# A change to a kernel

A Trainium2 kernel in raw Bass. Each change is traced through the code before it is run; then its result is given, and at the end why.

## The inputs

From the reference program:

~~~python
kernel_name = 'mk_macaron_d1_jaxref_r8_19df3a'
~~~

The reference program's inputs, by name, type and shape:

~~~text
L0_attn_x: float32 [2, 1024, 256]
L0_attn_Wq: float32 [256, 256]
L0_attn_Wk: float32 [256, 256]
L0_attn_Wv: float32 [256, 256]
L0_attn_Wo: float32 [256, 256]
L0_attn_Wg1: float32 [256, 16]
L0_attn_Wg2: float32 [16, 256]
L0_attn_norm_weight: float32 [256]
L0_ffn_gate_weight: float32 [32, 256]
L0_ffn_w1: float32 [32, 128, 256]
L0_ffn_w2: float32 [32, 256, 128]
L0_ffn_w3: float32 [32, 128, 256]
L0_ffn_sw1: float32 [256, 256]
L0_ffn_sw2: float32 [256, 256]
L0_ffn_sw3: float32 [256, 256]
~~~

## The kernel

This version passes the check below. Parts that the changes do not touch are left out, as marked.

~~~python
import itertools
import numpy as np
import concourse.bass as bass
from concourse import mybir
from contextlib import ExitStack
F32 = mybir.dt.float32
F16 = mybir.dt.float16
I32 = mybir.dt.int32
ALU = mybir.AluOpType
ACT = mybir.ActivationFunctionType
AX = mybir.AxisListType
P = 128
B, N, H = 2, 1024, 256
T = B * N
NT = T // P
KC = H // P
E, I = 32, 128
NG, TOPG, TOPK = 8, 3, 6
EG = E // NG
# ... lines 20 to 22 left out
CH = N // P
# ... lines 24 to 31 left out
WE = KC * 2 * I
WG = EG * WE
RX = 8
# ... lines 35 to 37 left out
EARLY = 2
GONE, DONE = 6, 7
REST = TOPK - EARLY
ADDS = REST + EARLY - 1
# ... lines 42 to 44 left out
KEEP = 28
RO = 4
PADG, PADE = 2 * NG - TOPG, E + 8 - TOPK
TB, KS = 512, SI // P
QKV = 3 * H
SLOT = 48
SPARE = 32
RB = 2
# ... lines 53 to 61 left out
CONST, CONST_W = constant_layout()
OWN, OWN_W = CONST["odd"][0], CONST_W - CONST["odd"][0]
# ... lines 64 to 67 left out
def hold(eng, sem, value, held):
    eng.wait_ge(sem, value)
    eng.sem_inc(held, 1)
class Chain:
    def __init__(self, eng, sem):
        self.eng, self.sem, self.n, self.k = eng, sem, 0, 0
    def __call__(self, ins):
        self.n, self.k = self.n + 1, self.k + 1
        ins.then_inc(self.sem, 1)
        self.eng.wait_ge(self.sem, self.n)
    def loop(self, turns, steps, body, start=0):
        before = self.n
# ... lines 80 to 84 left out
def program(nc, x_in, w13_in, w2_in, gate_in, sw13_in, sw2_in, wqkv_in, wg1_in, wg2_in, wo_in, nw_in,
            const_in, turn_in, out, table, y_table, columns_table):
    ctx = ExitStack()
    with ctx:
        def sb(name, shape, dt=F32):
            return ctx.enter_context(nc.sbuf_tensor(name, shape, dt))
        def sem(name):
            return ctx.enter_context(nc.semaphore(name))
        bank = [ctx.enter_context(nc.psum_tensor(f"bank{i}", [P, 512], F32)) for i in range(8)]
        x = sb("x", [P, NT * H])
        w13, w2 = sb("w13", [P, E * WE]), sb("w2", [P, E * H])
# ... lines 96 to 101 stand in the diff
        ident = c("ident")
        s_c, s_big, s_shared = sem("s_c"), sem("s_big"), sem("s_shared")
        s_held, s_half, s_fill = sem("s_held"), sem("s_half"), sem("s_fill")
        s_again = [sem(f"s_again{n}") for n in range(T // TB)]
        s_rows, s_yst = [sem(f"s_rows{u}") for u in range(RX)], [sem(f"s_yst{u}") for u in range(RY)]
        e_xp, e_in, e_xt, e_h, e_s, e_g, e_gp, e_gt, e_yp, e_y = (
            sem(f"e_{n}") for n in ("xp", "in", "xt", "h", "s", "g", "gp", "gt", "yp", "y"))
        ch, chp = Chain(nc.vector, sem("s_ch")), Chain(nc.gpsimd, sem("s_chp"))
        s_x = [sem(f"s_x{q}") for q in range(4)]
        def load_small(sp):
            sp.dma_start(const[:, :], const_in[:, 0:OWN]).then_inc(s_c, 16)
            sp.dma_start(gate[:, :], gate_in).then_inc(s_c, 16)
# ... lines 114 to 117 left out
        def load_experts(sp):
            for g in range(NG):
                sp.dma_start(w13[:, g * WG:(g + 1) * WG], w13_in[:, g * WG:(g + 1) * WG]).then_inc(s_big, 16)
            for g in range(NG // 2):
                sp.dma_start(w2[:, g * WG:(g + 1) * WG], w2_in[:, g * WG:(g + 1) * WG]).then_inc(s_big, 16)
        N_BIG = NG + NG // 2
        spared = [part[:, i * H:(i + 1) * H] for part, n in ((w13, GONE * WE // H), (w2, GONE)) for i in range(n)]
        s_early = [sem(f"s_early{n}") for n in range(EARLY)]
        def inverse_root(chp, out, value, ready):
            chp(nc.gpsimd.tensor_tensor(out, value, eps_ln[:, :], ALU.add))
            nc.gpsimd.tensor_tensor(out, out, half[:, :], ALU.pow).then_inc(ready, 1)
# ... lines 129 to 135 left out
        def ffn(f):
            with ExitStack() as mem:
                combine, share = (mem.enter_context(nc.sbuf_tensor(f"{n}_{f}", [P, NT * TOPK], dt))
                                  for n, dt in (("combine", I32), ("share", F32)))
                ring, sw13, sw2 = (mem.enter_context(nc.sbuf_tensor(f"{n}_{f}", [P, width], F32)) for n, width in (
                    ("ring", KC * SPAN), ("sw13", KC * 2 * SI), ("sw2", KS * H)))
                if f == 0:
                    at = list(itertools.accumulate([(NB % RR + 1) * P, HEADS * P * B, 4 * H]))
                    area, staged = (ring[:, a:b] for a, b in itertools.pairwise(at))
                    back = [ring[:, b * REST * H:(b + 1) * REST * H] for b in range(RB)]
# ... lines 146 to 156 left out
                else:
                    moe(f, combine, share, ring, None, sw13, sw2)
        def moe(f, combine, share, ring, area, sw13, sw2):
            with ExitStack() as mem:
                def sb(name, shape, dt=F32):
                    return mem.enter_context(nc.sbuf_tensor(f"{name}_{f}", shape, dt))
# ... lines 163 to 173 stand in the diff
                at = list(itertools.accumulate([0, P, 2 * P, P, E, E, E, E, E, E, 6 * NT, NT * 8, W6, W6,
                                                P // 2, P // 2, W6 // 2, W6 // 2]))
                ones, own, most, start, end, few, count, first_row, pad, st, top_slot, *others = (
                    mids[:, a:b] for a, b in itertools.pairwise(at))
                inti, intj = (a.bitcast(I32) for a in others[:2])
                before16, ones16, lo16, hi16 = (a.bitcast(F16) for a in others[2:])
# ... lines 180 to 188 stand in the diff
                    spare = (NB % RR + 1) * P
                    again = [ring[:, SPAN + spare:SPAN + spare + KC * TB], ring[:, 0:KC * TB],
                             *(w13[:, reread + n * KC * TB:reread + (n + 1) * KC * TB] for n in range(2))]
                    at_edge = [part[:, a:a + H] for part, at, n in (
                        (w13, GONE * WE, (DONE - GONE) * WE // H), (w2, GONE * H, DONE - GONE),
                        (ring, spare, (SPAN + EDGE * P - spare) // H),
# ... lines 195 to 212 stand in the diff
                    taken += width
                assert taken <= KC * T
                parts += [work[:, k * TOPK * P // 2:(k + 1) * TOPK * P // 2] for k in range(2 * RO - 5)]
# ... lines 216 to 223 stand in the diff
                s_own, s_which, s_slots, s_known = sem("s_own"), sem("s_which"), sem("s_slots"), sem("s_known")
                s_h, s_si, s_g, s_y, s_yc = (sem(n) for n in ("s_h", "s_si", "s_g", "s_y", "s_yc"))
# ... lines 226 to 234 stand in the diff
                bX, bH, bG, bY = bank[0:2], bank[2:4], bank[4:6], bank[6:8]
                done, read = f * NQ, f * NP
                def v3(ap, k):
                    return ap.rearrange("p (t k) -> p t k", k=k)
                def wide(ap, k):
                    return ap.unsqueeze(2).broadcast_to([P, ap.shape[1], k])
# ... lines 241 to 244 left out
                with nc.Block() as block:
                    @block.sync
                    def _(sp):
                        if f == 0:
                            load_small(sp)
                        sp.dma_start(sw13[:, :], sw13_in).then_inc(s_shared, 16)
# ... lines 251 to 262 stand in the diff
                                columns_table[:, 0:KC * len(LATE) * TB].rearrange("p (k i t) -> p k i t", k=KC, t=TB),
                                xnT[:, :].rearrange("p (k i t) -> p k i t", k=KC, t=TB)[:, :, LATE[0]::2, :]).then_inc(s_st, 16)
                            load_experts(sp)
                            sp.wait_ge(s_big, N_BIG * 16)
                        def store(it, u):
# ... lines 268 to 277 left out
                            sp.sem_inc(s_there, 4)
                        turns = NQ // 2 // RY - 2
                        if f == 0:
                            with sp.Fori(0, FILLS) as it:
                                sp.dma_start(
                                    y_table.rearrange("(p t) h -> p t h", t=ST)[:, bass.ds(it * FILL + ST - FILLS * FILL, FILL), :],
                                    w13[:, 0:FILL * H].rearrange("p (t h) -> p t h", h=H)).then_inc(s_fill, 16)
# ... lines 285 to 301 left out
                        if f == 0:
                            for u in range(RY):
                                sp.wait_ge(s_yst[u], NQ // 2 // RY * 16)
                            sp.sem_inc(s_there, 4)
# ... lines 306 to 308 left out
                        if f == 1:
                            outs = out.rearrange("(q t p) h -> q p t h", q=4, p=P)
                            w = NT * H // 4
                            for q in range(4):
                                sp.wait_ge(s_add, (TOPK - 1) * PAIRS + (q + 1) * PAIRS // 4)
# ... lines 314 to 317 left out
                    def _(pool):
                        if f == 0:
# ... lines 320 to 341 stand in the diff
                            if q >= AHEAD[f]:
                                pool.wait_ge(e_xp, read + q - AHEAD[f] + 1)
                            for a in range(2):
                                t = 2 * q + a
                                pool.indirect_dma_start(
                                    out=rows[q % RX][:, a * H:(a + 1) * H], out_offset=None, in_=table,
                                    in_offset=bass.IndirectOffsetOnAxis(ap=slots[:, t:t + 1], axis=0)
                                ).then_inc(s_rows[q % RX], 16)
# ... lines 350 to 354 left out
                        for n in range(columns):
                            k = TOPK - 1 - n
                            for i in range(NT):
# ... lines 358 to 362 left out
                                if f == 1 and KEEP - NT <= g < KEEP and g % 2 == 0:
                                    pool.wait_ge(e_xp, read + NP - RX + (g - KEEP + NT) // 2 + 1)
                                if g == (KEEP if f else NT):
                                    pool.wait_ge(e_h, done + GONE * NT // 2)
                                    pool.wait_ge(e_yp, done + GONE * NT // 2)
# ... lines 368 to 380 left out
                    def _(act):
                        if f == 0:
                            act.wait_ge(s_half, 1)
                            nc.scalar.activation(start[:, 0:1], half[:, 0:1], ACT.Silu)
                        act.wait_ge(s_c, 32)
# ... lines 386 to 392 stand in the diff
                        def silu(it):
                            act.wait_ge(s_h, it + 1)
# ... lines 395 to 399 left out
                        def exponentials():
                            act.wait_ge(s_d, 1)
                            nc.scalar.activation(wts[:, :], equal[:, :], ACT.Exp).then_inc(s_e, 1)
# ... lines 403 to 412 left out
                        def gate(q, u):
# ... lines 414 to 417 left out
                        def output(q, u, lap):
# ... lines 419 to 422 left out
                            nc.scalar.copy(y[u // 2][:, u % 2 * 2 * H:(u % 2 + 1) * 2 * H], bY[u % 2][:, :]).then_inc(e_y, 1)
# ... lines 424 to 454 left out
                        if f == 1:
                            def scaled(n, a=0, b=PAIRS):
# ... lines 457 to 459 left out
                                for p in range(a, b):
# ... lines 461 to 463 left out
                                    if done_before >= len(bR):
                                        act.wait_ge(s_add, done_before - len(bR) + 1)
# ... lines 466 to 469 left out
                                    last.then_inc(s_scaled, 1)
# ... lines 471 to 483 left out
                    def _(dve):
                        def stats(i):
                            if f == 0 and i % 4 == 0:
                                dve.wait_ge(s_x[i // 4], 16)
                            ch(nc.vector.bn_stats(st[:, 6 * i:6 * i + 6], x[:, i * H:(i + 1) * H]))
                            dve.sem_inc(s_held, 1)
                            nc.vector.bn_aggr(mv[:, 2 * i:2 * i + 2], st[:, 6 * i:6 * i + 6]).then_inc(s_var, 1)
                        def norm(i):
                            if i % 2 == 0:
                                dve.wait_ge(s_rstd, i // 2 + 1)
# ... lines 494 to 502 stand in the diff
                            norm(i)
                            norm(i + 1)
                        lg = bL[:, 0:E16]
                        def found(out, val, n, pad, k):
# ... lines 507 to 511 left out
                            for i in range(NT):
                                last = nc.vector.match_replace(out[:, pad * i:pad * (i + 1)], top[:, 8 * i:8 * i + 8],
                                                               val[:, pad * i:pad * (i + 1)], 3e38)
                            ch(last)
                        def by_group(ap):
# ... lines 517 to 525 stand in the diff
                            v3(val, PADE)[:, :, 0:E].rearrange("p t (g e) -> p t g e", e=EG), by_group(lg),
                            v3(group_out, PADG)[:, :, 0:NG].unsqueeze(3).broadcast_to([P, NT, NG, EG]), ALU.add))
                        found(val_out, val, E, PADE, TOPK)
                        nc.vector.tensor_scalar(by_place(msk16[:, :]), v3(val_out, PADE)[:, :, 0:E].rearrange(
                            "p t (g e) -> p t g e", e=EG), 3e38, None, ALU.is_equal).then_inc(s_chosen, 1)
                        ch(nc.vector.tensor_reduce(red[:, :], v3(lg, E), AX.X, ALU.max))
                        nc.vector.tensor_tensor(by_place(equal[:, :]), by_group(lg), red[:, :].unsqueeze(2).unsqueeze(3)
                                                .broadcast_to([P, NT, NG, EG]), ALU.subtract).then_inc(s_d, 1)
# ... lines 534 to 733 left out
                    def _(pe):
# ... lines 735 to 793 left out
                        def tokens_of_slots(i):
                            pe.wait_ge(s_ohh, i + 1)
                            pe.wait_ge(s_ohs, i + 1)
                            for k in range(TOPK):
                                last = nc.tensor.matmul(
                                    bIdx[:, 0:NB], v3(oh[i % RO], TOPK)[:, :, k], v3(ohh[i % RO], TOPK)[:, 0:NB, k],
# ... lines 800 to 806 stand in the diff
                                logits(i - 1)
                        if f == 0:
# ... lines 809 to 817 left out
                        nc.tensor.matmul(bPos[:, 0:2 * ST], ones[:, 0:P], own[:, 0:2 * ST], start=True, stop=True).then_inc(s_which, 1)
                        pe.wait_ge(s_slots, 1)
                        pe.wait_ge(s_own, 2)
                        nc.tensor.transpose(bIdx[:, 0:P], most[:, :], ident).then_inc(s_which, 1)
# ... lines 822 to 830 left out
                        def transpose_in(q, u, lap):
                            pe.wait_ge(s_rows[u], (f * (NP // RX) + lap + 1) * 32)
# ... lines 833 to 887 left out
                        pe.wait_ge(s_big, (N_BIG + 2 * f) * 16)
# ... lines 889 to 898 left out
                        if f == 0:
                            pe.wait_ge(s_here, 16)
                            pe.wait_ge(e_in, NP)
                            late_products(area, sw13, 0, 0).then_inc(s_h, 1)
# ... lines 903 to 912 left out
        def attention(share, back, back_ok, gather_rows, all_there, shared, area, sw13, sw2, staged, ring):
            with ExitStack() as mem:
                def sb(name, shape, dt=F32):
                    return mem.enter_context(nc.sbuf_tensor(f"{name}_a", shape, dt))
                def pair(name, width, rows=P):
                    return [sb(f"{name}{b}", [rows, width]) for b in range(B)]
                def sem(name):
                    return ctx.enter_context(nc.semaphore(f"a_{name}"))
                st, mv, shift = pair("st", 6), pair("mv", 2), pair("shift", 1)
                power, root = pair("power", HEADS + 1), pair("root", HEADS + 1)
# ... lines 923 to 938 stand in the diff
                zero_ok, own_ok, scaled_ok, wg_ok = sem("zero"), sem("own"), sem("scaled"), sem("wg")
# ... lines 940 to 948 stand in the diff
                late_h, late_si, late_g, late_y, late_yc = shared
                H0, Y0 = len(NOW), 2 * len(NOW)
                def c_(name, a=0, b=None):
                    o, w = CONST[name]
                    return own[:, o - OWN + a:o - OWN + (w if b is None else b)]
# ... lines 954 to 957 left out
                def tile_of(j):
                    return j // B, j % B
                def x_of(j):
                    n, b = tile_of(j)
                    return x[:, (n + b * CH) * H:(n + b * CH + 1) * H]
                def at(stage, j):
# ... lines 964 to 969 stand in the diff
                    return j + 5
                with nc.Block() as block:
                    @block.sync
                    def _(sp):
                        def load_turn(n):
                            sp.dma_start(turn[n % 2][:, :], turn_in[:, n * 4 * H:(n + 1) * 4 * H]).then_inc(turn_ok[n % 2], 16)
                        sp.dma_start(wqkv[:, :], wqkv_in).then_inc(in_ok, 16)
# ... lines 977 to 979 left out
                        sp.dma_start(own[:, :], const_in[:, OWN:]).then_inc(own_ok, 16)
                        for dst, src in ((wo, wo_in), (nw, nw_in)):
# ... lines 982 to 984 left out
                        for n in range(2, CH):
# ... lines 986 to 994 stand in the diff
                            heads(swap[:, :])[:, :, o:o + HD // 2], heads(qk[:, :])[:, :, i:i + HD // 2],
                            heads(turn[n % 2][:, 2 * H:])[:, :, o:o + HD // 2], ALU.mult)
                    @block.gpsimd
                    def _(pool):
                        def swapped(j, b):
                            n = j // B
                            pool.wait_ge(silu_ok, j + 1)
                            pool.wait_ge(turn_ok[n % 2], (n // 2 + 1) * 16)
                            if j:
                                pool.wait_ge(rot_ok, j)
                            swap_half(nc.gpsimd, n, 0).then_inc(swap_ok, 1)
                        def roots(j):
# ... lines 1007 to 1016 left out
                                pool.wait_ge(shift_ok, last_of(j + 3, NT))
# ... lines 1018 to 1023 stand in the diff
                        for j in range(RB - 5, NT + 2):
                            roots(j - 1)
                            if j + 5 < NT:
                                pool.wait_ge(add_ok, (j + 5 - RB + 1) * ADDS)
# ... lines 1028 to 1033 stand in the diff
                            if n:
                                pe.wait_ge(late_g if half else late_si, H0 + n)
                            late_products(area, sw13, n, half).then_inc(late_h, 1)
# ... lines 1037 to 1045 left out
                        def transpose_x(j, b):
                            pe.wait_ge(xn_ok, j + 1)
                            if j > 3:
                                pe.wait_ge(xa_ok, j - 3)
# ... lines 1050 to 1052 left out
                        def project_qk(j, b):
                            pe.wait_ge(xt_ok, j + 1)
                            if j:
                                pe.wait_ge(silu_ok, j)
# ... lines 1057 to 1063 left out
                        def project_v(j, b):
                            if j:
                                pe.wait_ge(sg_ok, j)
# ... lines 1067 to 1100 left out
                        def scores(j, b):
# ... lines 1102 to 1106 left out
                            for c in range(KC):
                                for q in range(2):
                                    for r in range(4):
                                        rows, at = slice(32 * r, 32 * r + 32), (c * 2 + q) * P
# ... lines 1111 to 1162 left out
                        def project_o(j, b):
                            pe.wait_ge(y_ok, j + 1)
                            pe.wait_ge(xt_ok, last_of(j + 4, NT))
                            if j == 0:
                                pe.wait_ge(scaled_ok, 1)
                            for k in range(KC):
# ... lines 1169 to 1174 stand in the diff
                        late_results(0)
                        late_results(1)
# ... lines 1177 to 1196 left out
                        scores(1, 1)
                        for j in STEPS:
# ... lines 1199 to 1213 stand in the diff
                            act.wait_ge(shift_ok, j + 1)
                            if j >= B:
                                act.wait_ge(xT_ok, j - B + 1)
                            nc.scalar.activation(xn[b][:, :], x_of(j), ACT.Identity, bias=shift[b][:, :], scale=root[j % 2][:, HEADS:]
                                                 ).then_inc(xn_ok, 1)
                        def copy_xt(j, b):
                            act.wait_ge(xT_ok, j + 1)
                            if j >= B:
                                act.wait_ge(g_ok, j - B + 1)
                            nc.scalar.copy(xt[b][:, :], bXP[:, 0:H]).then_inc(xt_ok, 1)
                        def silu(j, b):
# ... lines 1225 to 1228 left out
                            nc.scalar.activation(qk[:, :], bQK[:, :], ACT.Silu).then_inc(silu_ok, 1)
# ... lines 1230 to 1237 left out
                        def gate_weights():
                            act.wait_ge(wg_ok, 1)
                            nc.scalar.copy(wg[:, :], bO[:, :]).then_inc(wg_ok, 1)
                        def copy_qk(j, b):
# ... lines 1242 to 1248 left out
                            nc.scalar.copy(qT[b][:, :], bTT[:, 0:H]).then_inc(kq_ok, 1)
                        def sigmoid_gate(j, b):
                            act.wait_ge(g_ok, j + 1)
                            if j >= B:
                                act.wait_ge(u_ok, j - B + 1)
                            nc.scalar.activation(sg[b][:, :], bVG[:, H:2 * H], ACT.Sigmoid).then_inc(sg_ok, 1)
# ... lines 1255 to 1261 left out
                        def spread_roots(j, b):
                            act.wait_ge(root_ok, roots_done(j))
                            if j:
                                act.wait_ge(wide_ok, j)
# ... lines 1266 to 1271 stand in the diff
                                act.wait_ge(late_g, H0 + n)
                            for k in range(KS):
# ... lines 1274 to 1299 left out
                        sigmoid_gate(1, 1)
                        silu(2, 0)
# ... lines 1302 to 1313 stand in the diff
                            def stage(j, b):
                                n, _ = tile_of(j)
                                i = n + b * CH
# ... lines 1317 to 1320 left out
                                else:
                                    dve.wait_ge(add_ok, j * ADDS + k)
# ... lines 1323 to 1326 left out
                                nc.vector.scalar_tensor_tensor(x_of(j), row, share[:, col:col + 1], x_of(j), ALU.mult, ALU.add
                                                               ).then_inc(add_ok, 1)
                            return stage
                        def stats(j, b):
                            dve.wait_ge(add_ok, (j + 1) * ADDS)
                            nc.vector.bn_stats(st[b][:, :], x_of(j)).then_inc(mv_ok, 1)
                        def moments(j, b):
                            dve.wait_ge(mv_ok, j * 2 + 1)
                            nc.vector.bn_aggr(mv[b][:, :], st[b][:, :]).then_inc(mv_ok, 1)
# ... lines 1336 to 1341 left out
                        def shifted_mean(j, b):
# ... lines 1343 to 1345 left out
                            nc.vector.scalar_tensor_tensor(shift[b][:, :], mv[b][:, 0:1], -1.0, root[j % 2][:, HEADS:],
                                                           ALU.mult, ALU.mult).then_inc(shift_ok, 1)
# ... lines 1348 to 1367 left out
                        def sine_half(j, b):
                            n = j // B
                            if j:
                                dve.wait_ge(rot_ok, j)
# ... lines 1372 to 1374 left out
                        def rotate(j, b):
                            dve.wait_ge(cos_ok, 2 * j + 2)
                            dve.wait_ge(swap_ok, j + 1)
                            nc.vector.tensor_tensor(rot[b][:, :], rot[b][:, :], swap[:, :], ALU.add).then_inc(rot_ok, 1)
# ... lines 1379 to 1387 left out
                        def gated(j, b):
                            dve.wait_ge(o_ok, j + 1)
                            dve.wait_ge(sg_ok, j + 1)
                            if j >= B:
                                dve.wait_ge(p_ok, j - B + 1)
                            nc.vector.tensor_tensor(u[b][:, :], bO[:, 0:H], sg[b][:, :], ALU.mult).then_inc(u_ok, 1)
# ... lines 1394 to 1401 left out
                        def scale_heads(j, b):
                            dve.wait_ge(wide_ok, j + 1)
                            nc.vector.tensor_tensor(u[b][:, :], u[b][:, :], bO[:, H:2 * H], ALU.mult).then_inc(y_ok, 1)
# ... lines 1405 to 1410 stand in the diff
                            for k in range(KS):
                                last = nc.vector.tensor_tensor(late_gT[n][:, k * TB:(k + 1) * TB], late_s1[:, k * TB:(k + 1) * TB],
                                                               bLate[KS + k][:, :], ALU.mult)
# ... lines 1414 to 1463 left out
                        for j in STEPS:
# ... lines 1465 to 1472 left out
                            for k in range(ADDS):
                                at(add_rows(k), j + 4)
                                if k == 0:
                                    at(shifted_mean, j + 3)
# ... lines 1477 to 1484 stand in the diff
    p = np.arange(P)
    slope = 2.0 ** (-8.0 * (np.arange(HEADS) + 1.0) / HEADS)
    of = np.arange(H) // HD
    spare = np.where(np.arange(HEADS) == 0, SPARE, 0.0)
    values = {
        "ident": np.eye(P), "before": (p[:, None] < p[None, :]), "iota": np.tile(p, (P, 1)),
# ... lines 1491 to 1517 left out
def kernel(**inputs):
# ... lines 1519 to 1521 left out
    def rows(m, chunks):
# ... lines 1523 to 1525 left out
    w13 = np.stack([placed(a["w1"]), placed(a["w3"])]).reshape(2, NG, EG, I, KC, P).transpose(5, 1, 2, 4, 0, 3)
# ... lines 1527 to 1551 left out
~~~

## The check

Each version is built for the chip and then run in the instruction-level simulator with its race detector on. The run must end, and the outputs must be finite and agree with the reference within bounds. A version can fail by a data race, a semaphore race, a deadlock, NaN or inf, wrong values, a read of memory that it has not written, or a refusal by the build. The simulator fills memory that was never written with NaN and refuses most reads of bytes that still belong to an earlier tile. The race detector takes semaphore waits and drains, with what follows from them, as order. Queue order serves between TensorE's matmuls and transposes, except in the row-tile case below; on another engine it does not order a compute instruction's write after an earlier compute instruction's read, whatever the distance. It also counts as data races, when nothing orders them, two engines on one PSUM bank and 32-partition quadrant, reads included; two matmuls from different row tiles of one tiling mode into one bank and quadrant; and two Pool instructions in which different Q7 cores both read or both write the same 16 partitions, the cores being counted from each operand's start partition. A wait on an engine's compute instruction covers its earlier compute instructions. Most reads of SBUF or PSUM bytes last written under another tensor's name are refused, padding included.

## Change 1, to the kernel above

~~~diff
--- before.py
+++ after.py
@@ -96,6 +96,7 @@
         const = sb("const", [P, OWN])
         gate = sb("gate", [P, KC * E])
         half, eps_ln = sb("half", [P, 2]), sb("eps_ln", [P, 2])
+        held, low = sb("held", [P, NT * H]), sb("low", [P, NG - TOPG])
         def c(name, a=0, b=None):
             o, w = CONST[name]
             return const[:, o + a:o + (w if b is None else b)]
@@ -163,11 +164,11 @@
                 def sem(name):
                     return ctx.enter_context(nc.semaphore(f"{name}_{f}"))
                 E16, G16, W6 = NT * E, NT * NG, NT * TOPK
-                xnT, work = ring[:, 0:KC * T], ring[:, KC * T:2 * KC * T]
+                xnT, work = held[:, :] if f else ring[:, 0:KC * T], ring[:, KC * T:2 * KC * T]
                 blocks = ring[:, :].rearrange("p (k c) -> p k c", k=KC)
-                back = sb("back", [P, (KEEP if f else NT) * H])
-                xn = back[:, 0:NT * H]
-                rows = [back[:, u * 2 * H:(u + 1) * 2 * H] for u in range(RX)]
+                xn = held[:, 0:NT * H]
+                rows = [held[:, u * 2 * H:(u + 1) * 2 * H] for u in range(RX)]
+                own_rows = [held[:, i * H:(i + 1) * H] for i in range(NT)]
                 xt = [sb(f"xt{u}", [P, 2 * H]) for u in range(2)]
                 mids = sb("mids", [P, 6 * 2 * I])
                 es, eg, egT = ([mids[:, (2 * n + u) * 2 * I:(2 * n + u + 1) * 2 * I] for u in range(2)] for n in range(3))
@@ -180,9 +181,10 @@
                 if f == 0:
                     s1, gTs = sb("s1", [P, KS * TB]), [sb(f"gT{u}", [P, KS * TB]) for u in range(2)]
                     y = gTs
-                    returned = [back[:, i * H:(i + 1) * H] for i in range(NT)] + spared
+                    returned = own_rows + spared
                 else:
                     y = [sb(f"ey{u}", [P, 4 * H]) for u in range(RY)]
+                    more = sb("more", [P, (KEEP - NT) * H])
                     products = DONE * WE
                     s1, *gTs = [w13[:, products + n * KS * TB:products + (n + 1) * KS * TB] for n in range(3)]
                     reread = products + 3 * KS * TB
@@ -195,18 +197,18 @@
                         (ring, SPAN + spare + KC * TB, (SPAN - spare - KC * TB) // H)) for a in range(at, at + n * H, H)]
                     at_end = [part[:, a:a + H] for part, at, n in (
                         (w2, DONE * H, E - DONE), (w13, reread + 2 * KC * TB, (E * WE - reread - 2 * KC * TB) // H)) for a in range(at, at + n * H, H)]
-                    returned = [back[:, i * H:(i + 1) * H] for i in (*range(NT, KEEP), *range(NT))] + spared + at_edge
+                    returned = [more[:, i * H:(i + 1) * H] for i in range(KEEP - NT)] + own_rows + spared + at_edge
                     ENDED = len(returned)
                     returned = (returned + at_end)[0:TOPK * NT]
                 slots, which = sb("slots", [P, NB], I32), sb("which", [P, 2 * ST], I32)
                 last_of_column = sb("lastcol", [P, 1], I32)
                 top = sb("top", [P, NT * 8])
-                place, wts, equal = (back[:, NT * H + k * E16:NT * H + (k + 1) * E16] if f else sb(n, [P, E16])
+                place, wts, equal = (more[:, k * E16:(k + 1) * E16] if f else sb(n, [P, E16])
                                      for k, n in enumerate(("place", "wts", "equal")))
                 mv, rs = sb("mv", [P, NT * 2]), sb("rs", [P, NT])
                 red, red2 = sb("red", [P, NT]), sb("red2", [P, NT])
-                low, first_token, lap = sb("low", [P, NG - TOPG]), sb("first_token", [P, 1]), sb("lap", [P, 2])
-                msk16 = back[:, NT * H + 3 * E16:NT * H + 3 * E16 + E16 // 2].bitcast(F16) if f else sb("msk16", [P, E16], F16)
+                first_token, lap = sb("first_token", [P, 1]), sb("lap", [P, 2])
+                msk16 = more[:, 3 * E16:3 * E16 + E16 // 2].bitcast(F16) if f else sb("msk16", [P, E16], F16)
                 parts, taken = [], 0
                 for width in (NT * PADG, NT * PADG, NT * PADE, NT * PADE, *([TOPK * P // 2] * 6)):
                     parts.append(work[:, taken:taken + width])
@@ -216,8 +218,9 @@
                 group, group_out, val, val_out = parts[0:4]
                 iota6, *hots = [a.bitcast(F16) for a in parts[4:]]
                 oh, ohh = hots[0:RO], hots[RO:2 * RO]
-                s_var, s_rstd, s_xn, s_tr, s_xt, s_lg, s_st = (
-                    sem(n) for n in ("s_var", "s_rstd", "s_xn", "s_tr", "s_xt", "s_lg", "s_st"))
+                s_st = sem("s_st")
+                s_var, s_rstd, s_xn, s_tr, s_xt, s_lg = (
+                    sem(n) if f == 0 else None for n in ("s_var", "s_rstd", "s_xn", "s_tr", "s_xt", "s_lg"))
                 s_low, s_six, s_d, s_e = sem("s_low"), sem("s_six"), sem("s_d"), sem("s_e")
                 s_chosen, s_tot, s_pos, s_oh, s_ohh, s_ohs, s_idx = (
                     sem(n) for n in ("s_chosen", "s_tot", "s_pos", "s_oh", "s_ohh", "s_ohs", "s_idx"))
@@ -226,9 +229,9 @@
                 columns = TOPK if f else EARLY
                 s_back = [sem(f"s_back{k}") for k in range(columns)] if f else s_early
                 s_last = [sem(f"s_last{q}") for q in range(4)] if f else []
-                s_there, s_add, s_scaled = sem("s_there"), sem("s_add"), sem("s_scaled")
+                s_there, s_add, s_scaled = sem("s_there"), sem("s_add"), sem("s_scaled") if f else None
                 s_out, s_here = (sem("s_out"), None) if f else (None, sem("s_here"))
-                bT, bPos, bL, bIdx = bank[0:2], bank[1], bank[2], bank[3]
+                bT, bPos, bL, bIdx = bank[0:2], bank[1], bank[5] if f else bank[2], bank[3]
                 bS, bYs = (bank[0:4], bank[4:6]) if f else (bank[4:8], (bank[0], bank[2], bank[6], bank[7]))
                 bR, PAIRS = bank[6:8], NT // 2
                 its = range(T // TB) if f else NOW
@@ -251,12 +254,19 @@
                         sp.dma_start(sw2[:, :], sw2_in).then_inc(s_shared, 16)
                         tables = table.rearrange("(q t p) h -> q p t h", q=4, p=P)
                         for q in range(4):
-                            sp.wait_ge(s_xn, (q + 1) * NT // 4)
-                            sp.dma_start(tables[q], xn[:, q * NT // 4 * H:(q + 1) * NT // 4 * H].rearrange(
-                                "p (t h) -> p t h", h=H)).then_inc(s_st, 16)
+                            if f == 0:
+                                sp.wait_ge(s_xn, (q + 1) * NT // 4)
+                                stretch = xn[:, q * NT // 4 * H:(q + 1) * NT // 4 * H]
+                            elif (q + 1) * NT // 4 <= GONE * WE // H:
+                                stretch = w13[:, q * NT // 4 * H:(q + 1) * NT // 4 * H]
+                            else:
+                                stretch = w2[:, 0:NT // 4 * H]
+                            sp.dma_start(tables[q], stretch.rearrange("p (t h) -> p t h", h=H)).then_inc(s_st, 16)
                         if f == 1:
-                            sp.wait_ge(s_xt, NT)
                             sp.dma_start(columns_table, xnT[:, :]).then_inc(s_st, 16)
+                            sp.wait_ge(s_st, 5 * 16)
+                            sp.dma_start(w13[:, 0:GONE * WE], w13_in[:, 0:GONE * WE]).then_inc(s_big, 16)
+                            sp.dma_start(w2[:, 0:GONE * H], w2_in[:, 0:GONE * H]).then_inc(s_big, 16)
                         if f == 0:
                             sp.wait_ge(s_xt, NT)
                             sp.dma_start(
@@ -320,22 +330,24 @@
                             nc.gpsimd.memset(half[:, :], -0.5).then_inc(s_half, 1)
                             chp(nc.gpsimd.memset(eps_ln[:, :], LN_EPS))
                         def sentinels():
-                            for k in range(NG - TOPG):
-                                value = -3.1e38 - 5e36 * k
-                                nc.gpsimd.memset(low[:, k:k + 1], value)
-                                last = nc.gpsimd.memset(v3(group, PADG)[:, :, NG + k:NG + k + 1], value)
-                                if k < PADE - E:
-                                    last = nc.gpsimd.memset(v3(val, PADE)[:, :, E + k:E + k + 1], value)
+                            if f == 0:
+                                for k in range(NG - TOPG):
+                                    value = -3.1e38 - 5e36 * k
+                                    nc.gpsimd.memset(low[:, k:k + 1], value)
+                                    last = nc.gpsimd.memset(v3(group, PADG)[:, :, NG + k:NG + k + 1], value)
+                                    if k < PADE - E:
+                                        last = nc.gpsimd.memset(v3(val, PADE)[:, :, E + k:E + k + 1], value)
+                            else:
+                                for padded, pad, n in ((group, PADG, NG), (val, PADE, E)):
+                                    last = nc.gpsimd.tensor_copy(v3(padded, pad)[:, :, n:pad],
+                                                                 low[:, 0:pad - n].unsqueeze(1).broadcast_to([P, NT, pad - n]))
                             nc.gpsimd.memset(ones[:, :], 1.0)
                             nc.gpsimd.memset(most[:, :], 0.0)
                             nc.gpsimd.memset(ones16[:, :], 1.0).then_inc(s_low, 1)
-                        if f == 0:
-                            sentinels()
-                        for k in range(NT // 2):
+                        sentinels()
+                        for k in range(NT // 2 if f == 0 else 0):
                             pool.wait_ge(s_var, 2 * k + 2)
                             inverse_root(chp, rs[:, 2 * k:2 * k + 2], v3(mv[:, :], 2)[:, 2 * k:2 * k + 2, 1], s_rstd)
-                            if f == 1 and k == 1:
-                                sentinels()
                         pool.wait_ge(s_st, 80)
                         pool.wait_ge(s_slots, 1)
                         for q in range(NP):
@@ -386,7 +398,7 @@
                         nc.scalar.mul(first_token[:, :], c("token", 0, 1), float(P))
                         nc.scalar.copy(before16[:, :], c("before"))
                         nc.scalar.copy(v3(iota6, TOPK), wide(c("iota"), TOPK)).then_inc(s_six, 1)
-                        for i in range(NT):
+                        for i in range(NT if f == 0 else 0):
                             act.wait_ge(s_tr, i + 1)
                             nc.scalar.copy(xnT[:, :].rearrange("p (c t) -> p c t", c=KC)[:, :, i * P:(i + 1) * P],
                                            bT[i % 2][:, 0:H].rearrange("p (c t) -> p c t", c=KC)).then_inc(s_xt, 1)
@@ -494,9 +506,10 @@
                             nc.vector.tensor_scalar(xn[:, i * H:(i + 1) * H], x[:, i * H:(i + 1) * H],
                                                     mv[:, 2 * i:2 * i + 1], rs[:, i:i + 1],
                                                     ALU.subtract, ALU.mult).then_inc(s_xn, 1)
-                        stats(0)
-                        stats(1)
-                        for i in range(0, NT, 2):
+                        if f == 0:
+                            stats(0)
+                            stats(1)
+                        for i in range(0, NT if f == 0 else 0, 2):
                             if i + 2 < NT:
                                 stats(i + 2)
                                 stats(i + 3)
@@ -517,9 +530,10 @@
                             return ap.rearrange("p (t g e) -> p t g e", g=NG, e=EG)
                         def by_place(ap):
                             return ap.rearrange("p (t e g) -> p t g e", g=NG, e=EG)
-                        dve.wait_ge(s_lg, NT)
+                        if f == 0:
+                            dve.wait_ge(s_lg, NT)
+                        ch(nc.vector.tensor_reduce(v3(group, PADG)[:, :, 0:NG], by_group(lg), AX.X, ALU.max))
                         dve.wait_ge(s_low, 1)
-                        ch(nc.vector.tensor_reduce(v3(group, PADG)[:, :, 0:NG], by_group(lg), AX.X, ALU.max))
                         found(group_out, group, NG, PADG, TOPG)
                         ch(nc.vector.tensor_scalar(group_out, group_out, -3e38, None, ALU.add))
                         ch(nc.vector.tensor_tensor(
@@ -800,7 +814,7 @@
                                     start=(i == 0 and k == 0), stop=(i == NT - 1 and k == TOPK - 1))
                             last.then_inc(s_idx, 1)
                         pe.wait_ge(s_c, 32)
-                        for i in range(NT + 1):
+                        for i in range(NT + 1 if f == 0 else 0):
                             if i < NT:
                                 transpose_tile(i)
                             if i:
@@ -923,16 +937,18 @@
                 free = RB * REST * H
                 xn, xt = [[ring[:, free + k * H:free + (k + 1) * H] for k in (n, n + 1)] for n in (0, 2)]
                 assert free + 4 * H <= (NB % RR + 1) * P
-                wg = sb("wgate", [P, KC * H])
-                turn, own = [sb("turn", [P, 4 * H]), sw13], sb("own", [P, OWN_W])
-                qk, swap, rot = sb("qk", [P, 2 * H]), sb("swap", [P, 2 * H]), pair("rot", 2 * H)
+                wqkv, wg, turn0, qk, swap = (held[:, a:b] for a, b in itertools.pairwise(
+                    itertools.accumulate([0, KC * QKV, KC * H, 4 * H, 2 * H, 2 * H])))
+                turn, own = [turn0, sw13], sb("own", [P, OWN_W])
+                rot = pair("rot", 2 * H)
                 qT, kx = pair("qT", H), [[staged[:, (2 * q + b) * H:(2 * q + b + 1) * H] for b in range(B)] for q in range(2)]
                 score, vz = [area[:, b * HEADS * P:(b + 1) * HEADS * P] for b in range(B)], pair("vz", HEADS * SLOT)
                 sg, u, state = (pair(n, H) for n in ("sg", "u", "state"))
                 sq, spread = sw2[:, 0:H], sw2[:, H:2 * H]
                 late_s1 = area[:, KC * len(LATE) * TB:KC * (len(LATE) + 1) * TB]
                 late_gT = [area[:, KC * (len(LATE) + 1) * TB:KC * (len(LATE) + 2) * TB], staged]
-                wqkv, wo, nw = sb("wqkv", [P, KC * QKV]), sb("wo", [P, KC * H]), sb("nw", [P, KC])
+                wo, nw = sb("wo", [P, KC * H]), sb("nw", [P, KC])
+                next_st, next_mv, next_rs = pair("next_st", 6), sb("next_mv", [P, 2 * NT]), sb("next_rs", [P, NT])
                 wg1, wg2 = sb("wg1", [HEADS, H]), sb("wg2", [HEADS, H])
                 turn_ok = [sem(f"turn{b}") for b in range(B)]
                 in_ok, low_ok, wo_ok = sem("in"), sem("low"), sem("wo")
@@ -940,9 +956,10 @@
                 sum_ok = sem("sum")
                 (add_ok, mv_ok, var_ok, root_ok, shift_ok, xn_ok, xT_ok, xt_ok, qkp_ok, silu_ok, cos_ok, swap_ok, rot_ok,
                  tt_ok, kq_ok, sp_ok, sm_ok, v_ok, vz_ok, g_ok, sg_ok, o_ok, u_ok, sq_ok, ms_ok, eps_ok, spread_ok, wide_ok, y_ok,
-                 p_ok, xa_ok) = (
+                 p_ok, xa_ok, next_mv_ok, next_var_ok, next_root_ok, next_xn_ok, next_xT_ok, next_xt_ok, next_lg_ok) = (
                     sem(n) for n in ("add mv var root shift xn xT xt qkp silu cos swap rot tt kq sp sm v vz  g sg o u sq "
-                                     "ms eps spread wide y p xa").split())
+                                     "ms eps spread wide y p xa next_mv next_var next_root next_xn next_xT next_xt next_lg").split())
+                bNext, bLg = (bank[4], bank[6]), bank[5]
                 bS, bQK, bVG, bXP, bO = bank[0:4], bank[4], bank[5], bank[6], bank[7]
                 bTT = bank[0]
                 bLate, bLateY = bank[0:4], (bank[5], bank[7], bank[1], bank[2])
@@ -964,6 +981,12 @@
                     if 0 <= j < NT:
                         stage(j, j % B)
                 STEPS = range(1, NT + 2)
+                STATS_IN = {12: (0, 1, 2, 3, 4, 5), 13: (6, 7), 14: (8, 9, 10, 11), 15: (12, 13), 16: (14,), 17: (15,)}
+                ROOTS_IN = {12: (0, 1, 2), 13: (3,), 14: (4, 5), 15: (6,), 17: (7,)}
+                NORMS_IN = {13: (0, 1, 2, 3), 14: (4, 5, 6, 7), 15: (8, 9, 10, 11), 16: (12, 13), 17: (14, 15)}
+                def place_of(j):
+                    n, b = tile_of(j)
+                    return n + b * CH
                 def roots_of(j):
                     return slice(0 if 0 <= j < NT else HEADS, HEADS + 1 if j + 4 < NT else HEADS)
                 def roots_done(j):
@@ -986,9 +1009,6 @@
                             sp.wait_ge(cos_ok, 2 * (n * B - 2))
                             sp.wait_ge(swap_ok, n * B - 2)
                             load_turn(n)
-                        sp.wait_ge(add_ok, NT * ADDS)
-                        sp.dma_start(w13[:, 0:GONE * WE], w13_in[:, 0:GONE * WE]).then_inc(s_big, 16)
-                        sp.dma_start(w2[:, 0:GONE * H], w2_in[:, 0:GONE * H]).then_inc(s_big, 16)
                     def swap_half(engine, n, a):
                         o, i = a * HD // 2, (1 - a) * HD // 2
                         return engine.tensor_tensor(
@@ -1018,6 +1038,10 @@
                             nc.gpsimd.tensor_tensor(root[j % 2][:, at], power[j % 2][:, at],
                                                     half[:, 0:1].broadcast_to([P, at.stop - at.start]), ALU.pow
                                                     ).then_inc(root_ok, 1)
+                        def next_roots(m):
+                            pool.wait_ge(next_var_ok, 2 * m + 2)
+                            inverse_root(chp, next_rs[:, 2 * m:2 * m + 2],
+                                         next_mv[:, :].rearrange("p (t k) -> p t k", k=2)[:, 2 * m:2 * m + 2, 1], next_root_ok)
                         pool.wait_ge(all_there, ST + 4)
                         for j in range(RB):
                             gather_rows(j, j % B)
@@ -1028,6 +1052,8 @@
                                 gather_rows(j + 5, (j + 5) % B)
                             if j > -2:
                                 at(swapped, j + 2)
+                            for m in ROOTS_IN.get(j, ()):
+                                next_roots(m)
                     @block.tensor
                     def _(pe):
                         def late_in(n, half):
@@ -1169,6 +1195,31 @@
                                 last = nc.tensor.matmul(bXP[:, H:2 * H], u[b][:, k * P:(k + 1) * P], wo[:, k * H:(k + 1) * H],
                                                         start=(k == 0), stop=(k == KC - 1))
                             last.then_inc(p_ok, 1)
+                        def next_transpose(j):
+                            pe.wait_ge(next_xn_ok, j + 1)
+                            if j > 1:
+                                pe.wait_ge(next_xt_ok, j - 1)
+                            else:
+                                pe.wait_ge(silu_ok, NT)
+                                pe.wait_ge(xt_ok, NT)
+                            for k in range(KC):
+                                last = nc.tensor.transpose(bNext[j % 2][:, k * P:(k + 1) * P],
+                                                           spared[place_of(j)][:, k * P:(k + 1) * P], ident)
+                            last.then_inc(next_xT_ok, 1)
+                        def next_logits(j):
+                            pe.wait_ge(next_xt_ok, j + 1)
+                            if j == 0:
+                                pe.wait_ge(sg_ok, NT)
+                            i = place_of(j)
+                            for k in range(KC):
+                                last = nc.tensor.matmul(bLg[:, i * E:(i + 1) * E], held[:, k * T + i * P:k * T + (i + 1) * P],
+                                                        gate[:, k * E:(k + 1) * E], start=(k == 0), stop=(k == KC - 1))
+                            last.then_inc(next_lg_ok, 1)
+                        def prepare(a, b, c, d):
+                            for j in range(a, b):
+                                next_transpose(j)
+                            for j in range(c, d):
+                                next_logits(j)
                         late_in(0, 1)
                         late_in(1, 0)
                         late_in(1, 1)
@@ -1199,15 +1250,28 @@
                             at(project_v, j + 1)
                             at(project_o, j - 2)
                             at(inter, j)
+                            if j == NT - 1:
+                                prepare(2, 4, 0, 0)
                             at(within, j)
                             at(transpose_x, j + 2)
                             at(update, j)
+                            if j == NT - 1:
+                                prepare(4, 6, 0, 4)
                             at(gate_out, j + 1)
                             at(transpose_qk, j + 1)
+                            if j == NT - 2:
+                                prepare(0, 2, 0, 0)
+                            if j == NT:
+                                prepare(6, 8, 4, 6)
+                                prepare(8, 10, 6, 8)
                             at(project_qk, j + 2)
                             at(mean_squares, j)
                             at(widen, j - 1)
                             at(scores, j + 1)
+                        prepare(10, 12, 8, 10)
+                        prepare(12, 14, 10, 12)
+                        prepare(14, 16, 12, 14)
+                        prepare(0, 0, 14, 16)
                     @block.scalar
                     def _(act):
                         def norm(j, b):
@@ -1266,6 +1330,14 @@
                             nc.scalar.copy(heads(spread[:, :]),
                                            root[j % 2][:, 0:HEADS].unsqueeze(2).broadcast_to([P, HEADS, HD])
                                            ).then_inc(spread_ok, 1)
+                        def next_columns(j):
+                            act.wait_ge(next_xT_ok, j + 1)
+                            if j == 0:
+                                act.wait_ge(g_ok, NT)
+                                act.wait_ge(rot_ok, NT)
+                            i = place_of(j)
+                            nc.scalar.copy(held[:, :].rearrange("p (c t) -> p c t", c=KC)[:, :, i * P:(i + 1) * P],
+                                           bNext[j % 2][:, 0:H].rearrange("p (c t) -> p c t", c=KC)).then_inc(next_xt_ok, 1)
                         def late_silu(n):
                             act.wait_ge(late_h, H0 + 2 * n + 1)
                             if n:
@@ -1302,12 +1374,23 @@
                         for j in STEPS:
                             at(norm, j + 2)
                             at(copy_v, j + 1)
+                            if j == NT - 1:
+                                next_columns(0)
+                                next_columns(1)
                             at(spread_roots, j - 1)
                             at(copy_xt, j + 2)
+                            if j == NT - 1:
+                                for t in range(2, 6):
+                                    next_columns(t)
                             at(square, j)
+                            if j == NT - 1:
+                                for t in range(6, 10):
+                                    next_columns(t)
                             at(copy_qk, j + 1)
                             at(sigmoid_gate, j + 1)
                             at(silu, j + 2)
+                        for t in range(10, NT):
+                            next_columns(t)
                     @block.vector
                     def _(dve):
                         def add_rows(k):
@@ -1405,6 +1488,16 @@
                         def add(j, b):
                             dve.wait_ge(p_ok, j + 1)
                             nc.vector.tensor_tensor(x_of(j), x_of(j), bXP[:, H:2 * H], ALU.add).then_inc(xa_ok, 1)
+                        def next_stats(j):
+                            dve.wait_ge(xa_ok, j + 1)
+                            nc.vector.bn_stats(next_st[j % 2][:, :], x_of(j)).then_inc(next_mv_ok, 1)
+                            dve.wait_ge(next_mv_ok, j + 1)
+                            nc.vector.bn_aggr(next_mv[:, 2 * j:2 * j + 2], next_st[j % 2][:, :]).then_inc(next_var_ok, 1)
+                        def next_norm(j):
+                            dve.wait_ge(next_root_ok, j // 2 + 1)
+                            dve.wait_ge(add_ok, NT * ADDS)
+                            nc.vector.tensor_scalar(spared[place_of(j)], x_of(j), next_mv[:, 2 * j:2 * j + 1],
+                                                    next_rs[:, j:j + 1], ALU.subtract, ALU.mult).then_inc(next_xn_ok, 1)
                         def late_product(n):
                             dve.wait_ge(late_si, H0 + n + 1)
                             dve.wait_ge(late_h, H0 + 2 * n + 2)
@@ -1477,8 +1570,16 @@
                             at(stats, j + 4)
                             at(moments, j + 4)
                             at(variance, j + 4)
+                            for t in NORMS_IN.get(j, ()) if j < NT else ():
+                                next_norm(t)
+                            for t in STATS_IN.get(j, ()) if j < NT else ():
+                                next_stats(t)
                             at(scale_heads, j - 1)
                             at(mean_square, j)
+                            for t in STATS_IN.get(j, ()) if j >= NT else ():
+                                next_stats(t)
+                            for t in NORMS_IN.get(j, ()) if j >= NT else ():
+                                next_norm(t)
         ffn(0)
         ffn(1)
 def constants():
~~~

### Trace

1. The hunks in order.
 - Setup: adds outer `held` [P, 4096] and moves `low` outside `moe`.
 - `moe` views: `xn`, `rows`, `own_rows` and, for f=1, `xnT` become views of `held`. `back` goes; f=1 gets `more` (12 rows of H).
 - `returned`, `place`, `wts`, `equal` and `msk16` are renamed onto `more` and `held`.
 - Semaphores: `s_var` to `s_lg` exist for f=0 only. `bL` is bank 5 for f=1.
 - Sync: f=1 stores the table from `w13`/`w2` stretches, then `columns_table`, waits `s_st` 80, and reloads the spared experts.
 - Pool, ACT, DVE, PE in `moe`: norm, transpose and logits are skipped for f=1; `sentinels` copies `low`.
 - Attention: `wqkv`, `wg`, `turn0`, `qk`, `swap` sit in `held`; new `next_*` buffers and semaphores; `bNext = (bank[4], bank[6])`, `bLg = bank[5]`.
 - Attention stages: `next_stats`, `next_roots`, `next_norm`, `next_transpose`, `next_columns`, `next_logits`, spread over steps 12 to 17 and, for the last tiles' transposes, copies and logits, after the loop. The sync reload leaves.

2. Sizes. `held` views are 1536+512+1024+512+512 = 4096, which is NT*H = 16*256. `spared` has 12 rows in `w13` (3072/256) and 6 in `w2`. The table stretches take rows 0–3, 4–7, 8–11 from `w13`, and `w2[:, 0:1024]` for q=3, which are `spared[12..15]`. `next_norm` writes `spared[place_of(j)]` for all 16 places, so every stored byte has a writer under the same tensor name. SBUF: 16 KiB moves from `back` or the attention buffers to `held`, and f=1 trades 28 KiB for 16+12. Growth is a few hundred bytes.

3. Does `next_norm` overwrite early rows that `add_rows` still reads from `spared`? It has `dve.wait_ge(add_ok, NT * ADDS)`, all 80 adds. That wait closes it, and it replaces the one removed from the sync queue.

4. Does f=1's reload overwrite `w13` before the stores read it? `sp.wait_ge(s_st, 5 * 16)` stands before the two loads. `s_st` is created per f, and five DMAs increment it by 16, so 80 requires all five.

5. `next_columns` writes `held` over `wqkv`, `wg`, `turn0`, `qk` and `swap`. It waits `g_ok` 16 and `rot_ok` 16 at j=0. `g_ok` is the last gate product on TensorE, which follows the last `project_qk` and `project_v` in queue order. `rot_ok` 16 is the last rotation, after the reads of `qk`, `swap` and the turn on DVE, and through `swap_ok` after Pool's. The old contents are dead by then.

6. DVE: `next_stats` waits `xa_ok` j+1, then `next_mv_ok` j+1 before `bn_aggr`. `next_roots(m)` waits `next_var_ok` 2m+2, and `next_norm` waits `next_root_ok` j//2+1. Step 13 norms 0–3 need roots 0 and 1, whose stats ran at step 12. The last is norm 15 at step 17, after stats 15 at step 17 and root 7 at Pool step 17. The counts close and no cycle appears.

7. Bank 5. `next_logits(0)` waits `sg_ok` 16. `copy_v(15)` precedes `sigmoid_gate(15)` on ACT, so both readers of `bVG` are covered if `copy_v` is its other reader. Each logits group is its two matmuls back to back, so a later `first_mm` in that bank clears bits, not finished sums; the Trainium skill's PSUM page says this. `update` is among omitted lines, so its bank is not known.

8. Bank 4, even tiles: `next_transpose(0)` waits `silu_ok` 16, and the reader of `bQK` shown is `silu`. Later even tiles wait `next_xt_ok` j−1, the copy of tile j−2, from the same bank. This alternation closes for transposes against copies.

9. Bank 6, odd tiles. `bXP` is bank 6, and `project_o` still writes `bXP[:, H:2 * H]` there. Are those matmuls ordered with ACT's read of `bNext[1][:, 0:H]`? Different columns give no relief: the skill's PSUM page makes two engines on one bank and quadrant a collision at disjoint columns too. Both accesses cover 128 partitions.

10. Run the PE queue. Step 14 (`j == NT - 2`): `project_v(15)`, `project_o(12)`, `inter`, `within`, `update`, `gate_out(15)`, `transpose_qk(15)`, then `prepare(0, 2, 0, 0)`. Tile 1 goes to bank 6 and raises `next_xT_ok` to 2. After it come `mean_squares(14)`, `widen(13)`, `scores(15)`. Step 15 has no `project_v(16)` and starts with `project_o(13)`, a write to bank 6. Its waits are `y_ok` ≥ 14 and `xt_ok` ≥ `last_of(17, NT)`; the body of `last_of` is omitted, but whatever it returns, `xt_ok` counts the old `copy_xt`, the last of which is in ACT step 13. Neither counts `next_columns`.

11. Run ACT. Step 14: `copy_v(15)`, `spread_roots(13)`, `square(14)`, `copy_qk(15)`, `sigmoid_gate(15)`. Step 15 starts with `next_columns(0)` and `next_columns(1)`; the second reads bank 6 after `next_xT_ok` ≥ 2.

12. Is there an indirect order? Before `project_o(13)`, the PE stages consume ACT results: `kq_ok` from `copy_qk(15)`, squares of 14 and spread roots of 13, all ACT step 14. `y_ok` 14 comes from `scale_heads(13)` in DVE step 14, which waits `wide_ok` 14 from `widen(13)`. ACT results issued after `next_columns(1)` are `spread_roots(14)` and `square(15)`, used in PE step 15 after `project_o(13)`. `next_xt_ok` is a new semaphore, waited on only in `next_transpose` and `next_logits`; its first waiter, `next_transpose(2)`, comes after `project_o(13)` and `inter(15)`. In the other direction, `next_columns(1)` waits for nothing that `project_o(13)` raises. Some waits of these stages are omitted, but none can name the new semaphore, and a wait there on `square(15)` would be circular, as it needs step 15's output. The two accesses are unordered.

13. The same bank has further pairs. `next_transpose(3)` in step 15 follows `project_o(13)` with no `xa_ok` wait, so DVE's `add(13)` read is unprotected in the printed lines; the old `transpose_x` had `pe.wait_ge(xa_ok, j - 3)` for this. `project_o(14)` in step 16 likewise follows odd tile 5, whose copy no PE wait covers before it.

14. f=1 remainder: `sentinels` reads `low`, written by Pool in f=0. DVE's group max now precedes `s_low`, but writes only columns 0:NG, apart from the sentinel columns. No earlier failure shows here.

15. Weighing. Buffers, reload and counts close. The bank 6 pair, ACT's `next_columns(1)` read against TensorE's `project_o(13)` write, has no order on any schedule and comes before f=1. The forecast is a data race, as a PSUM bank conflict in attention's last steps.

Verdict before the run: it fails with a data race (chance of passing: 9 in 100).

### Result

The version failed with a data race.

~~~text
PsumBankConflict: PSUM bank conflict (core 0): PE WRITE(bank6) and the earlier Activation READ(bank6) both use PSUM bank 6, partitions 0-31, and nothing orders them: the earlier instruction is Activation instruction #463 and engine PE is only synchronized with Activation instructions through #460.
Prior Instruction I-6388 : ACT TensorCopy wait:S[a_next_xT]>=2 out=[dt.float32@held_set+1024:[[4096, 128], [2048, 2], [1, 128]]] in=[dt.float32@bank6_set:[[512, 128], [1, 256]]]  update:S[a_next_xt]++1
Current Instruction I-5805 :  PE Matmult wait:S[a_xt]>=16 out=[dt.float32@bank6_set+256:[[512, 128], [1, 256]]] in=[dt.float32@wo_a_set:[[512, 128], [1, 256]], dt.float32@u1_a_set:[[256, 128], [1, 128]]] start_tensor_calc=True stop_tensor_calc=False tile_size=(128, 128) tile_position=(0, 0) 
~~~

## Trying a fix

Steps 9 to 12 found this fault: Activation #463 is `next_columns(1)` (`a_next_xT` >= 2), the PE matmul is `project_o(13)` (`a_xt` >= 16). Step 13's pairs share it. Odd tiles can leave bank 6; bank 4 suffices if pairs of transposes and copies alternate, without delaying `project_o`.

~~~diff
--- before.py
+++ after.py
@@ -960,5 +960,5 @@
                     sem(n) for n in ("add mv var root shift xn xT xt qkp silu cos swap rot tt kq sp sm v vz  g sg o u sq "
                                      "ms eps spread wide y p xa next_mv next_var next_root next_xn next_xT next_xt next_lg").split())
-                bNext, bLg = (bank[4], bank[6]), bank[5]
+                bNext, bLg = (bank[4][:, 0:H], bank[4][:, H:2 * H]), bank[5]
                 bS, bQK, bVG, bXP, bO = bank[0:4], bank[4], bank[5], bank[6], bank[7]
                 bTT = bank[0]
@@ -1199,5 +1199,5 @@
                             pe.wait_ge(next_xn_ok, j + 1)
                             if j > 1:
-                                pe.wait_ge(next_xt_ok, j - 1)
+                                pe.wait_ge(next_xt_ok, j // 2 * 2)
                             else:
                                 pe.wait_ge(silu_ok, NT)
@@ -1332,5 +1332,5 @@
                                            ).then_inc(spread_ok, 1)
                         def next_columns(j):
-                            act.wait_ge(next_xT_ok, j + 1)
+                            act.wait_ge(next_xT_ok, j // 2 * 2 + 2)
                             if j == 0:
                                 act.wait_ge(g_ok, NT)
~~~

Both tiles of a pair are transposed into halves of bank 4 before either is copied, and the next pair waits for both copies, so bank 6 is left to `project_o` and `add`. Every `prepare` call takes whole pairs and every copy block is even, so no circular wait appears. The remaining risk is an omitted user of bank 4 or 5 in the last steps, or a later fault that this race hid. Chance of passing: 70 in 100.

The patched version passed the check.

The check finds no unordered pair in the patched version, which was not run on a chip. The patch cures the fault. It gives up the overlap of an even tile's copy with its partner's transpose. A `next_xt_ok` wait in `project_o` was another place to order the reported pair; it was not run, and it would not order `next_transpose(3)` after the read of `add(13)`. "Step 13's pairs share it" is too wide: PE's use of `square(15)` already covered tile 5's copy. The three hunks were run together only.

## Why change 1 failed

The deciding rule is the check's: two engines on one bank and quadrant need an order, and disjoint columns do not help. Before the change ACT's reader of bank 6 here was `copy_xt`, and `project_o`'s wait on `xt_ok` covered it; `next_columns` raises another semaphore.

A run on a chip could go wrong: the Trainium skill's PSUM page says overlapping accesses raise `PSUM_COLLISION` and readers mostly get wrong data. Whether they overlap there was not run.

The trace in hindsight. The forecast was right. Steps 9 to 12 decided it, naming the exact pair.

Step 13 has a false clause: "whose copy no PE wait covers before it". In ACT step 15 `next_columns(2)` to `next_columns(5)` precede `square(15)`, and PE step 15 runs `mean_squares(15)` before `project_o(14)`. Step 12 itself says PE uses `square(15)` there, so tile 5's copy is covered; the wait itself is in left-out lines.

Step 13's other pair, `next_transpose(3)` against `add(13)`, rests on a left-out placement and was not run; the patched version lacks it, since bank 6 leaves `bNext`.

The result settles step 12's doubt about omitted waits. Steps 5 and 7 also lean on left-out bodies; the patched version's pass shows no fault there.

To carry over. When new work borrows a PSUM bank that an existing stage still writes, check that its waits, direct or through other stages, reach past the new reader, whatever the columns: a wait on the old reader's counter does not cover a new reader that runs after the counted reads.
